# Two-layer image state-space block with selective scans in four directions

A Trainium2 kernel in Tile, and a series of changes to it. Each change is traced through the code, then its result is given.

Each layer normalises the tokens, projects and convolves them, and runs selective scans along rows and columns in both directions before a gated output projection. In `scans`, `units` gives 24 units (`PER`) per entry of `GROUPS`. Iteration `j` issues `stage_B` or `stage_t` for unit `j + 1`, due `begin` calls from `early`, `stage_a(j + 2)`, `stage_b(j)` where `by_rows(j)` holds, `stage_r(j - LAG)`, `stage_s(j)`, `stage_c(j - 1)`, and last the due `steps`. A step of `prelude(k)` with slot s is issued at the end of iteration floor(24(k - 1) + s), or of iteration 0 where that is negative, while a `begin` with that slot is issued earlier in the same iteration. Engine calls go through `Ordered`, which keeps each engine in program order, and most scratch tags, PSUM tag `"v"` among them, have one slot that passes from tile to tile.

## The inputs

The reference program's inputs, by name, type and shape:

~~~text
x: float32 [1, 64, 64, 96]
L0_conv_in_proj_w: float32 [96, 384]
L0_conv_conv_w: float32 [192, 1, 3, 3]
L0_conv_conv_b: float32 [192]
L0_conv_x_proj_w: float32 [192, 38]
L0_conv_dt_proj_w: float32 [6, 192]
L0_conv_dt_proj_b: float32 [192]
L0_conv_A_log: float32 [192, 16]
L0_conv_D_skip: float32 [192]
L0_conv_out_proj_w: float32 [192, 96]
L0_conv_ln_g: float32 [192]
L0_conv_ln_b: float32 [192]
L1_conv_in_proj_w: float32 [384, 96]
L1_conv_conv_w: float32 [192, 1, 3, 3]
L1_conv_conv_b: float32 [192]
L1_conv_x_proj_weight: float32 [4, 38, 192]
L1_conv_dt_projs_weight: float32 [4, 192, 6]
L1_conv_dt_projs_bias: float32 [4, 192]
L1_conv_A_logs: float32 [4, 192, 16]
L1_conv_Ds: float32 [4, 192]
L1_conv_ln_gamma: float32 [192]
L1_conv_ln_beta: float32 [192]
L1_conv_out_proj_w: float32 [96, 192]
~~~

## The kernel

This version passes the check below. Parts that the changes do not touch are left out, as marked.

~~~python
from contextlib import ExitStack
from functools import partial
import concourse.bass as bass
import concourse.tile as tile
from concourse import mybir
from concourse._compat import with_exitstack
from concourse.masks import make_identity
F32 = mybir.dt.float32
BF16 = mybir.dt.bfloat16
AF = mybir.ActivationFunctionType
ALU = mybir.AluOpType
AX = mybir.AxisListType
PSUM = bass.MemoryType.PSUM
DRAM = bass.MemoryType.DRAM
HW = 64
L = HW * HW
DM = 96
DI = 192
NS = 16
NP = NS // 2
RK = 6
TC = 1024
HT = TC // 2
NCH = L // TC
SR = HT // HW
NEAR = 3 * HW
FEWER = ((64, 1, 2), (32, 2, NP))
GONE = -106.0
NB = 96
NX = 2 * NB + 2 * RK
NC = NB + 2 * RK + NS
V_CW, V_CB, V_G, V_B, V_D = 0, 9, 10, 11, 12
NV = 16
HALF = (slice(0, 64), slice(64, 128))
# ... lines 35 to 47 left out
):
    nc = tc.nc
    const = ctx.enter_context(tc.tile_pool(name="const", bufs=1))
    pers = ctx.enter_context(tc.tile_pool(name="pers", bufs=1))
    wts = ctx.enter_context(tc.tile_pool(name="wts", bufs=1))
    swp = ctx.enter_context(tc.tile_pool(name="swp", bufs=1))
    dpool = ctx.enter_context(tc.tile_pool(name="dpool", bufs=1, space=DRAM))
    def table(name):
        tc.keep_in_program_order(nc.scalar.preload_act_table_set(name))
    def load_exp_ln():
        table("natural_log_exp_and_others")
    load_exp_ln()
    ident = const.tile([128, 128], F32, name="ident")
    make_identity(nc, ident)
    pos = const.tile([128, 128], F32, name="pos")
# ... lines 63 to 65 left out
    fold = const.tile([128, 128], F32, name="fold")
    for half in HALF:
        nc.vector.tensor_add(fold[:, half], ident[:, HALF[0]], ident[:, HALF[1]])
    fold2 = const.tile([128, 128], F32, name="fold2")
    nc.vector.tensor_scalar_mul(fold2, fold, 0.5)
    wide = []
    for h in range(2):
        t = const.tile([128, 128], F32, name=f"wide{h}")
# ... lines 74 to 77 left out
    one = const.tile([128, 1], F32, name="one")
    nc.vector.memset(one, 1.0)
    less1 = const.tile([128, 1], F32, name="less1")
    nc.vector.memset(less1, -1.0)
    lneps = const.tile([128, 1], F32, name="lneps")
    nc.vector.memset(lneps, 13.815510557964274)
    eps5 = const.tile([128, 1], F32, name="eps5")
    nc.vector.memset(eps5, 1e-5)
    gav = const.tile([DM, DM], F32, name="gav")
    i3 = const.tile([NB, 32], F32, name="i3")
    nc.vector.tensor_add(i3, ident[0:NB, 0:32], ident[0:NB, 32:64])
    nc.vector.tensor_add(i3, i3, ident[0:NB, 64:96])
    selh = const.tile([NB, NS, 2, 64], BF16, name="selh")
    for h in range(2):
# ... lines 92 to 96 left out
        )
    def pick(d, m):
        return selh[:, NP * d + m].rearrange("p a b -> p (a b)")
    less = const.tile([NB, NB], BF16, name="less")
    nc.vector.tensor_scalar_mul(less, ident[0:NB, 0:NB], -1.0)
    u = [pers.tile([128, L // 2], F32, name=f"u{T}") for T in range(3)]
    y = [pers.tile([128, L // 2], F32, name=f"y{T}") for T in range(3)]
    carry = pers.tile([128, 3, NP], F32, name="carry")
    xs = dpool.tile([DM, L], F32, name="xs")
    szd = [dpool.tile([3, 128, L // 2], F32, name=f"szd{l}") for l in range(2)]
    xp = ExitStack()
    xT = xp.enter_context(tc.tile_pool(name="xT0", bufs=1)).tile([DM + 1, L], F32, name="xT0")
    nc.gpsimd.memset(xT[DM : DM + 1], 1.0)
    ones, xT = xT, xT[0:DM]
    st = [pers.tile([DM, 8, 6], F32, name=f"st{l}") for l in range(2)]
    with tc.tile_pool(name="ld", bufs=8) as ld, tc.tile_pool(
        name="ldp", bufs=4, space=PSUM
    ) as ldp:
        xr = x.rearrange("(g p j) c -> g p j c", p=128, j=4)
        xts = [ld.tile([128, 4, DM], F32, tag="xt", name=f"xt{g}") for g in range(8)]
        for g in range(8):
            (nc.sync if g % 2 == 0 else nc.scalar).dma_start(out=xts[g], in_=xr[g])
        for g in range(8):
            pt = ldp.tile([DM, 4, 128], F32, tag="pt", name=f"pt{g}")
# ... lines 121 to 128 left out
    def columns(t, h, cols):
        return t.rearrange("p (c r w) -> p w c r", c=NCH, w=HW)[:, cols]
    def of_columns(t, h):
        return t.rearrange("p (w c h r) -> p w c h r", c=NCH, h=2, r=SR)[:, :, :, h, :]
    def along(d, t):
        return t[:, ::-1] if d else t
    def scan_weights(l, p, queue):
        D = 1 + l
        lp = 2 * l + p
        w = swp.tile([128, 2, 3, NC], F32, tag=f"xw{p}", name=f"xw{lp}")
        v = swp.tile([128, 2, 3, 128], F32, tag=f"dwb{p}", name=f"dwb{lp}")
        e = swp.tile([128, 2, 3, NS + 1], F32, tag=f"ab{p}", name=f"ab{lp}")
        a = swp.tile([128, 2, 2, 3, NP], F32, tag=f"am{p}", name=f"am{lp}")
# ... lines 142 to 169 left out
    def layer_weights(l, queue):
        w = {"st": st[l], "next": st[1]}
        w["ipw"] = wts.tile([DM, 2 * DI], F32, name=f"ipw{l}")
        queue.dma_start(out=w["ipw"], in_=ipw[l])
        v = w["v"] = wts.tile([128, 3, NV], F32, name=f"v{l}")
        op = w["op"] = wts.tile([128, 3, DM], F32, name=f"op{l}")
# ... lines 176 to 179 left out
        w["ds"] = wts.tile([128, 3], F32, name=f"ds{l}")
# ... lines 181 to 191 left out
    def row_of(rows, m, dst):
        for h, half in enumerate(HALF):
            q = 2 * m + h
            nc.sync.dma_start(
                out=dst[half], in_=rows[q : q + 1, :].to_broadcast(dst[half].shape)
            )
    def both(dst, src, queue=nc.sync):
        for half in HALF:
            for h in range(2):
                queue.dma_start(out=dst[half, ..., h, :], in_=src[HALF[h]])
    class Ordered:
        def __init__(self, engine):
            self.engine = engine
        def __getattr__(self, name):
            op = getattr(self.engine, name)
            return lambda *args, **more: tc.keep_in_program_order(op(*args, **more))
# ... lines 208 to 210 left out
    def near_scans(weights, ds):
        xw, dwb = (v[0] for v in weights[:2])
        WN = 4 * NEAR
        with ExitStack() as sc:
            once = sc.enter_context(tc.tile_pool(name="near", bufs=1, reuse_waits="tile"))
            nb = sc.enter_context(tc.tile_pool(name="nearb", bufs=2, reuse_waits="tile"))
            pps = sc.enter_context(tc.tile_pool(name="nearp", bufs=1, space=PSUM, reuse_waits="tile"))
            dram = sc.enter_context(tc.tile_pool(name="neard", bufs=1, space=DRAM))
            def parts(t):
                return t.rearrange("p (d w) -> p d w", w=NEAR)
            xd = once.tile([128, WN], F32, name="nxd")
            nc.gpsimd.memset(xd[96:128], 1.0)
            steady = once.tile([128, 2, NEAR], F32, name="steady")
# ... lines 224 to 227 left out
            top = once.tile([128, len(kinds), 3, 4], F32, name="top")
            most = once.tile([128, len(kinds) + 1, 3], F32, name="most")
            flag = once.tile([1, 1], mybir.dt.int32, name="flag")
            zeros = once.tile([1, 128], F32, name="zeros")
            nc.gpsimd.memset(zeros, 0.0)
            average = once.tile([128, 3, 128], F32, name="average")
            for T in range(3):
                act.mul(average[:, T], pos, ds[:, T : T + 1])
            def mean(c):
                if c % 2:
                    live["mean"] = pps.tile([128, 2, 512], F32, tag="B", name=f"nm{c}")
# ... lines 239 to 244 left out
            def centre(c):
                s, ps = slice(HT * c, HT * (c + 1)), live.pop(("mean", c))
                for T in range(3):
                    dve.scalar_tensor_tensor(
                        y[T][:, s], u[T][:, s], ds[:, T : T + 1], ps, ALU.mult, ALU.subtract
                    )
            us = S = once.tile([128, 3, 2, 2 * NEAR], F32, name="nus")
            k = NEAR // HW
            for T in range(3):
                ps = pps.tile([128, 2, 512], F32, tag="ymB"[T], name=f"nu{T}")
# ... lines 255 to 273 left out
            pj = pps.tile([128, 2, 512], F32, tag="j", name="npj")[0:NC, :, 0 : 2 * NEAR]
# ... lines 275 to 284 left out
            def stored(what, first):
                kept = {}
                for w in (NEAR, kinds[-1][0]):
                    rows = dram.tile([NS, 4 * w], F32, name=f"n{what}{w}")
# ... lines 289 to 291 left out
            def fetched(what, kept, i):
                n, m0, m1 = kinds[i]
                t = once.tile([128, m1 - m0, 4, n], F32, name=f"n{what}b{n}")
# ... lines 295 to 305 left out
            B = [fetched("B", rows, i) for i in range(len(kinds))]
            cb = [fetched("C", more, i) for i in range(len(kinds))]
            pd = []
            for T in range(3):
                if T == 0:
                    yb = pps.tile([128, 2, 512], F32, tag="y", name="npd0")
                if T == 2:
                    yb = pps.tile([128, 2, 512], F32, tag="m", name="npd2")
# ... lines 314 to 323 left out
            w, ln, t, v, sums = (
                once.tile([128, 3, 2 * NEAR], F32, name=f"n{nm}")
                for nm in ("w", "ln", "t", "v", "sums")
            )
            dt, du = (
                once.tile([128, 3, 2, 2 * NEAR], F32, name=f"n{nm}") for nm in ("dt", "du")
# ... lines 330 to 341 left out
            def across(t, T):
                for h in range(2):
                    sp.dma_start(out=t[HALF[1 - h], T, h, :], in_=t[HALF[h], T, h, :])
# ... lines 345 to 354 left out
            def sums_of(T):
                for h, half in enumerate(HALF):
                    act.copy(S[half, T, h], sums[half, T])
                across(S, T)
            def four(t, T):
                return t[:, T].rearrange("p q (d w) -> p (q d) w", w=NEAR)
            def reach():
# ... lines 362 to 370 left out
                live["most"] = pps.tile([128, 2, 512], F32, tag="j", name="nmost")[0:1, 0, 0:128]
                pe.transpose(live["most"], most[:, len(kinds), 0:1], ident)
            def reached():
                dve.reduce_max(most[0:1, len(kinds), 1:2], live.pop("most"), axis=AX.X)
                dve.tensor_scalar(flag, most[0:1, len(kinds), 1:2], GONE, None, ALU.is_le)
# ... lines 376 to 385 left out
            def operands(j):
                T, ks = units[j]
                long = sum(4 * kinds[i][0] * (kinds[i][2] - kinds[i][1]) for i in ks)
                a, wt, h, hc = live[j] = [
                    nb.tile([128, 1024], F32, tag=nm, name=f"n{nm}{j}", bufs=n)[:, 0:long]
# ... lines 391 to 412 left out
            def inputs(j):
                T, ks = units[j]
                b = live["b", j] = nb.tile([128, 1024], F32, tag="nb", name=f"nb{j}")
# ... lines 416 to 425 left out
            def scan(j):
# ... lines 427 to 429 left out
                b = pps.tile([128, 2, 512], F32, tag="m", name=f"nbw{j}")
# ... lines 431 to 439 left out
            def add(j):
# ... lines 441 to 443 left out
                if first:
                    live["y"] = pps.tile([128, 2, 512], F32, tag="y", name=f"ny{T}")
# ... lines 446 to 489 left out
            def near_mean(T):
                if T == 0:
                    live["mean"] = pps.tile([128, 2, 512], F32, tag="B", name="nmn")[:, 0]
# ... lines 493 to 556 left out
    GROUPS = [
# ... lines 558 to 560 left out
    def far_scans(weights):
        xw, dwb, (am, *_) = (v[0] for v in weights)
        with ExitStack() as sc:
            pre = sc.enter_context(tc.tile_pool(name="fpre", bufs=1))
            mn = sc.enter_context(tc.tile_pool(name="fmn", bufs=2))
            pps = sc.enter_context(tc.tile_pool(name="fps", bufs=1, space=PSUM))
            dram = sc.enter_context(tc.tile_pool(name="fdram", bufs=2, space=DRAM))
            carry = pre.tile([128, 3, NP], F32, name="fcarry")
            sums = pre.tile([128, 3], F32, name="fsums")
            xd = pre.tile([128, TC], F32, name="fxd")
            nc.vector.memset(xd[96:128], 1.0)
            halves = [slice(0, HT), slice(HT, TC)]
            load_exp_ln()
            def chunk(k, p, d, c):
# ... lines 575 to 577 left out
                for T in range(3):
                    ps = pps.tile([128, TC], F32, tag="m", name=f"fu{k}_{T}")
                    for h in range(2):
                        if p == 0:
                            nc.tensor.matmul(
                                ps[:, halves[h]], wide[h], u[T][:, HT * c : HT * (c + 1)],
                                start=True, stop=True,
                            )
                            continue
                        for q, s in enumerate(halves):
                            w0 = cols * c + cols // 2 * q
                            nc.tensor.matmul(
                                of_columns(ps[:, s], h), wide[h],
                                columns(u[T], h, slice(w0, w0 + cols // 2)), start=True, stop=True,
                            )
                    t = pre.tile([128, TC], F32, tag=f"us{T}", name=f"fus{k}_{T}")
                    nc.scalar.copy(t, ps)
                    us.append(t)
                ps = pps.tile([128, TC], F32, tag="m", name=f"fpj{k}")[0:NC]
                for s in halves:
                    for T in range(3):
                        nc.tensor.matmul(
# ... lines 600 to 603 left out
                C = dram.tile([NS, TC], F32, tag="C", name=f"fC{k}")
                nc.sync.dma_start(out=C, in_=xd[NC - NS : NC])
                B3 = pre.tile([NB, TC], BF16, tag="B3", name=f"fB3{k}")
                left = pre.tile([NB, TC], F32, tag="left", name=f"fleft{k}")
                nc.scalar.copy(B3, xd[0:NB])
                for r, of in ((32, xd), (64, xd), (64, left)):
                    q = slice(r, r + 32)
                    nc.gpsimd.tensor_sub(left[q], of[q], B3[q])
                    nc.gpsimd.tensor_copy(B3[q], left[q])
                for T in range(3):
                    ps = pps.tile([128, TC], F32, tag="m", name=f"fpd{k}_{T}")
                    for s in halves:
                        nc.tensor.matmul(
                            ps[:, s], dwb[96 : NC + 1, 0, T, :], xd[96 : NC + 1, s],
                            start=True, stop=True,
                        )
                    w, ln, t, dt, du, S = (
                        pre.tile([128, TC], F32, tag=nm, name=f"f{nm}{k}_{T}")
# ... lines 622 to 638 left out
                    yp = pps.tile([128, TC], F32, tag="y", name=f"fy{k}_{T}")
                    for m in range(NP):
                        cb, a, b, wt, h = (
                            mn.tile([128, TC], F32, tag=nm, name=f"f{nm}{k}_{T}_{m}")
# ... lines 643 to 645 left out
                        B = pps.tile([128, TC], F32, tag="B", name=f"fB{k}_{T}_{m}")
                        for s in halves:
                            nc.tensor.matmul(B[:, s], pick(0, m), B3[:, s], start=True, stop=True)
                        nc.scalar.activation(a, dt, AF.Exp, scale=am[:, 0, 0, T, m : m + 1])
                        nc.scalar.activation(
# ... lines 651 to 659 left out
                        nc.gpsimd.tensor_mul(cb, h, cb)
                        for s in halves:
                            nc.tensor.matmul(
                                yp[:, s], fold2, cb[:, s], start=(m == 0), stop=(m == NP - 1)
                            )
                    for h, half in enumerate(HALF):
                        if p == 0:
                            to, of = y[T][half, HT * c : HT * (c + 1)], yp[half, halves[h]]
                        else:
                            to = columns(y[T][half], h, slice(cols * c, cols * (c + 1)))
                            of = of_columns(yp[half], h)
                        nc.vector.tensor_add(to, of, to)
            for k, (p, d, c) in enumerate(GROUPS):
                chunk(k, p, d, c)
    def scans(weights, pps, ready, later):
        xw, dwb, _ = weights
        class Ordered:
            def __init__(self, engine):
                self.engine = engine
            def __getattr__(self, name):
                op = getattr(self.engine, name)
                return lambda *args, **more: tc.keep_in_program_order(op(*args, **more))
# ... lines 682 to 684 left out
        with ExitStack() as sc:
            pre = sc.enter_context(tc.tile_pool(name="pre", bufs=1, reuse_waits="tile"))
            mn = sc.enter_context(tc.tile_pool(name="mn", bufs=3, reuse_waits="tile"))
            dram = sc.enter_context(tc.tile_pool(name="dram", bufs=3, space=DRAM))
            am = []
            PER = 3 * NP
            LAG = 3
            halves = [slice(0, HT), slice(HT, TC)]
            state = [{} for _ in GROUPS]
            early = []
            xd = pre.tile([128, TC], F32, name="xd")
# ... lines 696 to 700 left out
            room += [(f"duT{e}", [128, 2, 3, 64], F32, 1) for e in range(4)]
            room += [("B3", [NB, TC], BF16, 3)]
            for tag, shape, kind, bufs in room:
                pre.tile(shape, kind, tag=tag, name=f"{tag}room", bufs=bufs)
            def spare(name, tag="v"):
                if tag[0] == "b":
                    return pps.tile([128, TC], F32, tag=tag, name=name)[:, 0:HT]
                return pps.tile([128, HT], F32, tag=tag, name=name)
# ... lines 709 to 711 left out
                def part(o):
                    return lambda s: s.rearrange("p (r two w) -> p r two w", two=2, w=HW)[:, :, o, :]
                return [(v[:, :, 0, :], part(0)), (v[:, :, 1, ::-1], part(1))]
            def chunk(t, c):
                return t[:, HT * c : HT * (c + 1)]
            def prelude(k):
                p, d, c = GROUPS[k]
                me = state[k]
                tags = ("y0", "y1", "y2", "b1", "v") if k == 0 else ("v",) * 5
                def turn(T):
                    t = pre.tile([128, HT // 2], F32, tag="turn", name=f"turn{k}_{T}")
                    v = views(u[T], c)[1][0]
                    t3 = t.rearrange("p (r w) -> p r w", w=HW)
                    act.copy(t3, v)
                    act.copy(v[:, :, ::-1], t3)
                def project(h):
                    ps = me["pj", h] = spare(f"pj{k}_{h}", tags[h])
                    for T in range(3):
                        pe.matmul(
# ... lines 731 to 733 left out
                def projected(h):
                    act.copy(xd[0:NC, halves[h]], me["pj", h][0:NC])
                def first_part(h):
                    if h == 0:
                        me["B3"] = pre.tile([NB, TC], BF16, tag="B3", name=f"B3{k}", bufs=3)
                    act.copy(me["B3"][:, halves[h]], me["pj", h][0:NB])
                def less_part(h):
                    pe.matmul(
                        me["pj", h][0:NB], less, me["B3"][:, halves[h]],
                        start=False, stop=True, skip_group_check=True,
                    )
                def next_part(part, h):
                    q = slice(0, 64 - 32 * part)
                    act.copy(me["B3"][q, halves[h]], me["pj", h][q])
                def rows():
                    me["C"] = dram.tile([NS, TC], F32, tag="C", name=f"C{k}")
                    sp.dma_start(out=me["C"], in_=xd[NC - NS : NC])
                def tokens_B():
                    ps = me["ps"] = spare(f"tB{k}", "v" if k else "b0")
                    for q in range(8):
                        pe.transpose(
# ... lines 755 to 757 left out
                def tokens_B_out():
                    t = me["BT"] = pre.tile([128, 8, NS], F32, tag="BT", name=f"BT{k}", bufs=2)
# ... lines 760 to 764 left out
                def tokens_du(e):
                    ps = me["ps"] = me["tu", e] = spare(
                        f"tu{k}_{e}", "v" if k else ("y2", "y1")[e % 2]
                    )
# ... lines 769 to 773 left out
                def tokens_du_out(e):
                    t = me["duT", e] = pre.tile(
                        [128, 2, 3, 64], F32, tag=f"duT{e}", name=f"duT{k}_{e}"
                    )
                    act.copy(t, me["tu", e][:, 0:384].rearrange("p (b h c) -> p h b c", h=2, c=64))
                def delta(T):
                    def begin():
                        ps = me["pd", T] = spare(f"pd{k}_{T}", tags[2 + T])
                        for h, half in enumerate(HALF):
                            pe.matmul(
                                ps[half], dwb[p][96 : NC + 1, d, T, half],
                                xd[96 : NC + 1, halves[h]], start=True, stop=True,
                            )
                    def new(nm, own):
                        t = me[nm, T] = pre.tile(
                            [128, HT], F32, tag=f"{nm}{T}" if own else nm, name=f"{nm}{k}_{T}"
                        )
                        return t
                    def absolute():
                        act.activation(new("su", True), me["pd", T], AF.Abs)
                    def positive():
                        act.activation(new("sp", True), me["pd", T], AF.Relu)
                    def exponent():
                        act.activation(new("w", False), me["su", T], AF.Exp, scale=-1.0)
                    def logarithm():
                        act.activation(new("ln", False), me["w", T], AF.Ln, bias=one)
                    def plus():
                        act.activation(me["pd", T], me["w", T], AF.Identity, bias=one)
                    def missed():
                        dve.scalar_tensor_tensor(
                            me["w", T], me.pop(("pd", T)), -1.0, me["w", T], ALU.add, ALU.subtract
                        )
                    def found():
                        pool.tensor_sub(me["ln", T], me["ln", T], me["w", T])
                    def whole():
                        pool.tensor_add(me["sp", T], me["sp", T], me["ln", T])
                    def times():
                        pool.tensor_mul(me["su", T], me["sp", T], chunk(u[T], c))
                    def by_scalar():
                        t = mn.tile([128, TC], F32, tag="hc", name=f"wl{T}", bufs=4)
                        w, ln = me["wl", T] = t[:, halves[0]], t[:, halves[1]]
                        tag, n = (("a", 3), ("h", 3), ("hc", 4))[T]
                        t = mn.tile([128, TC], F32, tag=tag, name=f"w1{T}", bufs=n)
                        w1 = me["w1", T] = t[:, halves[0]]
                        act.activation(w, me["pd", T], AF.Abs)
                        act.activation(w, w, AF.Exp, scale=-1.0)
                        act.activation(w1, w, AF.Identity, bias=one)
                        act.activation(ln, w, AF.Ln, bias=one)
                    def by_vector():
                        w, ln = me["wl", T]
                        dve.scalar_tensor_tensor(
                            w, me["w1", T], -1.0, w, ALU.add, ALU.subtract
                        )
                        dve.tensor_sub(ln, ln, w)
                        dve.scalar_tensor_tensor(
                            new("sp", True), me["pd", T], 0.0, ln, ALU.max, ALU.add
                        )
                        dve.tensor_mul(new("su", True), me["sp", T], chunk(u[T], c))
                    if k == 0:
                        return begin, by_scalar, by_vector
                    return [
                        begin, absolute, positive, exponent, logarithm, plus, missed,
                        found, whole, times,
                    ]
                def spread(T):
                    for nm, of in (("dt", "sp"), ("du", "su")):
                        t = me[nm, T] = pre.tile(
                            [128, TC], F32, tag=f"{nm}{T}", name=f"{nm}{k}_{T}"
                        )
                        queue = sp if k or nm == "dt" else pool
                        both(t.rearrange("p (h t) -> p h t", h=2), me[of, T], queue)
# ... lines 845 to 853 left out
                at = {
                    1: ((0, 1, 1.2, 2), (2, 3, 3.2, 4), 3, 4.1, 4.3),
                    2: ((-10.8, -10, -9.4, -9), (-9, -8, -7.4, -7), -8, -6.8, -5.95),
# ... lines 857 to 869 left out
                for T in range(3):
                    o, slots = 4 * T, (-1, -1, -1, 0, 1, 1, 2, 3, 4, 5)
                    if k == 1:
                        o, slots = 3 * T, (5, 5, 5, 6, 6, 6, 7, 8, 8.5 + T // 2, 9 + T // 2)
                    begin, *others = zip((o + slot for slot in slots), delta(T))
                    early.append((PER * (k - 1) + begin[0], begin[1]))
                    steps += others
# ... lines 877 to 884 left out
            ):
                parts = [delta(T) for T in range(3)]
                def softplus(T):
                    parts[T][1]()
                    parts[T][2]()
                    spread(T)
# ... lines 891 to 915 left out
                for h in range(2):
                    next_part(1, h)
                stage_B(0)
                parts[2][1]()
                stage_a(0)
                stage_a(1)
                steps = [(PER - 0.6, parts[2][2]), (PER - 0.5, lambda: spread(2))]
# ... lines 923 to 947 left out
            def product(k, i, e, h, n):
                me = state[k]
                if (h, n) == (0, 0):
                    me["bT", i, e] = mn.tile(
# ... lines 952 to 958 left out
            def in_psum(c, ready):
                r = ready["r", c] = pps.tile([128, HT], F32, tag="y0", name=f"r{c}")
                act.copy(r, chunk(u[0], c))
            def early_norms():
                steps = []
                squares = [chunk(u[T], 0) for T in range(3)]
                for c, lead, at, end in ((3, 0, 3, 9), (2, 4, 9, 15), (1, 12, 15, 21)):
                    me, mean = {}, chunk(u[1], c)
                    def average(me, c, of, T, what):
                        if T == 0:
                            me[what] = spare(f"{what}{c}")
                        pe.matmul(me[what], pos, of[T], start=(T == 0), stop=(T == 2))
                    def keep(me, mean):
                        act.copy(mean, me["em"])
                    def centre(T, c, mean):
                        pool.tensor_sub(chunk(y[T], c), chunk(y[T], c), mean)
                    def square(T, c):
                        act.activation(squares[T], chunk(y[T], c), AF.Square)
                    def root(me, c):
                        act.activation(chunk(u[0], c), me["ev"], AF.Ln, bias=eps5)
                        act.activation(chunk(u[0], c), chunk(u[0], c), AF.Exp, scale=-0.5)
# ... lines 980 to 992 left out
                steps += [(23.2, partial(in_psum, 3, ready))]
                return [(PER * (len(GROUPS) - 1) + at, step) for at, step in steps]
            units = [
                (k, T, 2 * i + odd)
                for k in range(len(GROUPS)) for i in range(NP // 2) for T in range(3)
                for odd in range(2)
            ]
            N = len(units)
            live = {}
            def fetch_c(k, m):
                cb = state[k]["C", m] = mn.tile([128, TC], F32, tag="cb", name=f"cb{k}_{m}")
                for h, half in enumerate(HALF):
                    q = 2 * m + h
                    sp.dma_start(
                        out=cb[half], in_=state[k]["C"][q : q + 1, :].to_broadcast(cb[half].shape)
                    )
            def by_rows(j):
                return j % 2 == 0 or j < 6
            def stage_B(j):
                k, T, m = units[j]
                ps = live["b", j] = pps.tile([128, TC], F32, tag=f"b{j % 2}", name=f"b{j}")
                for s in halves:
                    pe.matmul(
                        ps[:, s], pick(GROUPS[k][1], m), state[k]["B3"][:, s], start=True, stop=True
                    )
            def stage_t(j):
                k, T, m = units[j]
                ps = live["b", j] = pps.tile([128, TC], F32, tag="b1", name=f"b{j}")
                for e in range(4):
                    t = state[k]["bT", m // 2, e]
                    for h in range(2):
                        q = e + 4 * h
# ... lines 1025 to 1028 left out
            def stage_a(j):
                k, T, m = units[j]
                p, d, c = GROUPS[k]
                a = live["a", j] = mn.tile([128, TC], F32, tag="a", name=f"a{j}")
                act.activation(
                    a, state[k]["dt", T], AF.Exp, scale=am[p][:, 0, d, T, m : m + 1]
                )
            def stage_b(j):
                k, T, m = units[j]
                dve.tensor_mul(live["b", j], live["b", j], state[k]["du", T])
            def stage_s(j):
                k, T, m = units[j]
                p, d, c = GROUPS[k]
                h = live["h", j] = mn.tile([128, TC], F32, tag="h", name=f"h{j}")
                first = 0 if d == 0 else NCH - 1
# ... lines 1044 to 1047 left out
            def stage_k(j):
                k, T, m = units[j]
                p, d, c = GROUPS[k]
                if c != (NCH - 1 if d == 0 else 0):
                    act.copy(carry[:, T, m : m + 1], along(d, live["h", j])[:, TC - 1 : TC])
            def stage_c(j):
                k, T, m = units[j]
                hc = live["hc", j] = mn.tile([128, TC], F32, tag="hc", name=f"hc{j}", bufs=4)
                pool.tensor_mul(hc, live.pop(("h", j)), state[k]["C", m])
            def stage_r(j):
                k, T, m = units[j]
                p, d, c = GROUPS[k]
                v = live.pop(("hc", j))
                if m == 0:
                    ps = live["y", T] = pps.tile([128, HT], F32, tag=f"y{T}", name=f"ys{j}")
# ... lines 1063 to 1066 left out
                for h, half in enumerate(HALF):
                    pe.matmul(
                        ps[half], fold[:, 0:64], v[:, halves[h]], start=False, stop=(m == NP - 1)
                    )
            def stage_y(j):
                k, T, m = units[j]
                p, d, c = GROUPS[k]
                if m == NP - 1:
                    ps = live.pop(("y", T))
# ... lines 1076 to 1078 left out
            steps = [
                (PER * (k - 1) + slot, n, step)
                for k in range(len(GROUPS)) for n, (slot, step) in enumerate(prelude(k))
            ]
            steps += [(at, len(steps) + n, step) for n, (at, step) in enumerate(early_norms())]
            steps.sort(key=lambda at: at[:2])
            def unit(step, at):
                if 0 <= at < N:
                    step(at)
            for j in range(N + LAG + 2):
                for ahead, odd in ((4, 0), (1, 1)):
                    k, i = divmod(j + ahead, PER)
                    if i % 6 == 0 and 0 <= k < len(GROUPS):
                        fetch_c(k, i // 3 + odd)
                unit(stage_B if by_rows(j + 1) else stage_t, j + 1)
                while early and early[0][0] < j + 1:
                    early.pop(0)[1]()
                unit(stage_a, j + 2)
                if by_rows(j):
                    unit(stage_b, j)
                unit(stage_r, j - LAG)
                unit(stage_s, j)
                unit(stage_k, j - 1)
                unit(stage_y, j - LAG - 1)
                unit(stage_c, j - 1)
                while steps and steps[0][0] < j + 1:
                    steps.pop(0)[2]()
    def start_y(mul, ds, T, s=slice(0, L // 2)):
        mul(y[T][:, s], u[T][:, s], ds[:, T : T + 1])
    def head(l, xT, w):
        ipw_s, v, ds = w["ipw"], w["v"], w["ds"]
        with ExitStack() as sc:
            cv = sc.enter_context(tc.tile_pool(name=f"cv{l}", bufs=1, reuse_waits="tile"))
            cw = sc.enter_context(tc.tile_pool(name=f"cw{l}", bufs=4, reuse_waits="tile"))
            cvp = sc.enter_context(tc.tile_pool(name=f"cvp{l}", bufs=1, space=PSUM, reuse_waits="tile"))
            pad = [cv.tile([128, NCH, SR + 2, HW + 2], F32, name=f"pad{l}_{b}") for b in range(3)]
# ... lines 1115 to 1119 left out
            diag = cv.tile([128, 9, 128], F32, name=f"diag{l}")
            for k in range(9):
                act.mul(diag[:, k, :], ident, v[:, 2, V_CW + k : V_CW + k + 1])
            gst = cv.tile([DM, 7], F32, name=f"gst{l}")
# ... lines 1124 to 1126 left out
            def room(name, tag):
                return cvp.tile([128, HT], F32, tag=f"p{tag}", name=name)
            small = room(f"pm{l}", 0)
            pe.matmul(small[0:DM, 0:1], gav, gst[:, 0:1], start=True, stop=True)
            dve.tensor_copy(gm, small[0:DM, 0:1])
            dve.tensor_sub(gst[:, 3:4], gst[:, 0:1], gm)
            dve.tensor_mul(gst[:, 3:4], gst[:, 3:4], gst[:, 3:4])
            dve.tensor_add(gst[:, 4:5], gst[:, 3:4], gst[:, 1:2])
            pe.matmul(small[0:DM, 1:2], gav, gst[:, 4:5], start=True, stop=True)
            act.activation(rs, small[0:DM, 1:2], AF.Ln, bias=eps5[0:DM])
            act.activation(rs, rs, AF.Exp, scale=-0.5)
            ws = cv.tile([DM + 1, 2 * DI], F32, name=f"ws{l}")
            low = cv.tile([DM, DM + 1], F32, name=f"low{l}")
            pool.memset(low, 0.0)
            dve.scalar_tensor_tensor(low[:, DM:], gm, -1.0, rs, ALU.mult, ALU.mult)
            offset = room(f"of{l}", 1)[0 : DM + 1, 0 : 2 * DI]
            pe.matmul(offset, low, ipw_s, start=True, stop=True)
            dve.tensor_scalar_mul(ws[0:DM], ipw_s, rs)
            dve.tensor_copy(ws[DM:], offset[DM:])
            live = {}
            def project(b, c):
                ps = live["in", b, c] = room(f"in{l}_{b}_{c}", (c + c // 2) % 2)
                for h, half in enumerate(HALF):
                    g = 2 * c + h
                    pe.matmul(
                        ps[half], ws[:, 64 * b : 64 * b + 64], xT[:, g * 512 : (g + 1) * 512],
                        start=True, stop=True,
                    )
            def padded(b, c):
# ... lines 1156 to 1168 left out
            def gate(b, c):
                ps = live["z", b, c] = room(f"z{l}_{b}_{c}", c % 2)
                for h, half in enumerate(HALF):
                    g = 2 * c + h
                    pe.matmul(
                        ps[half], ws[:, DI + 64 * b : DI + 64 * b + 64],
                        xT[:, g * 512 : (g + 1) * 512], start=True, stop=True,
                    )
            def gated(b, c):
                sz = cw.tile([128, HT], F32, tag="sz", name=f"sz{l}_{b}_{c}", bufs=8)
                act.activation(sz, live.pop(("z", b, c)), AF.Silu)
                sp.dma_start(out=szd[l][b, :, HT * c : HT * (c + 1)], in_=sz)
            taps = [(i, j) for i in (1, 0, 2) for j in range(3)]
            def weight(b, i, j):
                k = V_CW + 3 * i + j
                return v[:, b, k : k + 1]
            def source(b, s, i, j):
                return pad[b][:, s, i : i + SR, j : j + HW]
            def silu(b, cut, of):
                act.activation(
                    u[b][:, cut].rearrange("p (c r w) -> p c r w", r=SR, w=HW), of(), AF.Silu,
                    bias=v[:, b, V_CB : V_CB + 1],
                )
            def whole(of):
                return live.pop(of).rearrange("p (c r w) -> p c r w", c=1, w=HW)
# ... lines 1194 to 1201 left out
            def tap_dve(b, c, k):
                i, j = taps[k]
                o, n = i * W2 + j, 1 if b == 2 else 2
                if k == 0:
                    live["acc", b, c] = cvp.tile(
# ... lines 1207 to 1216 left out
            def tap_act(b, c, k):
                t = cw.tile(
# ... lines 1219 to 1223 left out
            def tap_pool(b, c, k):
                acc = live["sum", b, c, 0]
                pool.tensor_add(acc, acc, live.pop(("tap", b, c, k)))
            steps = []
            def at(t, step, *args):
                steps.append((t, len(steps), partial(step, *args)))
# ... lines 1230 to 1279 left out
    def centre_all():
        with tc.tile_pool(name="fmean", bufs=2, space=PSUM) as ps:
            for c in range(NCH):
                cut = slice(HT * c, HT * (c + 1))
                pm = ps.tile([128, HT], F32, tag="m", name=f"fm{c}")
# ... lines 1285 to 1288 left out
    def tail(l, w, xT):
        op, v = w["op"], w["v"]
        with ExitStack() as sc:
            fin = sc.enter_context(tc.tile_pool(name=f"fin{l}", bufs=3, reuse_waits="tile"))
            fps = sc.enter_context(tc.tile_pool(name=f"fps{l}", bufs=2, space=PSUM, reuse_waits="tile"))
            order = range(NCH - 1, -1, -1)
            sz, live = {}, {}
            for c in order:
                for T in range(3):
                    t = sz[c, T] = fin.tile(
# ... lines 1299 to 1303 left out
            def at(c):
                return slice(HT * c, HT * (c + 1))
            def squares(c):
                for T in range(3):
                    sq = live["sq", c, T] = fin.tile([128, HT], F32, tag=f"sq{T}", name=f"sq{l}_{c}_{T}")
                    act.activation(sq, y[T][:, at(c)], AF.Square)
            def variance(c):
                pv = live["v", c] = fps.tile([128, HT], F32, tag="v", name=f"v_{l}_{c}")
                for T in range(3):
                    pe.matmul(pv, pos, live.pop(("sq", c, T)), start=(T == 0), stop=(T == 2))
            def root(c):
                low = live["low", c] = fin.tile([128, HT], F32, tag="low", name=f"low{l}_{c}")
                r = live["r", c] = fps.tile([128, HT], F32, tag="r", name=f"r{l}_{c}", bufs=1)
# ... lines 1317 to 1319 left out
            def result(c, T):
                q = live["g", c, T] = fin.tile([128, HT], F32, tag=f"g{T}", name=f"g{l}_{c}_{T}")
                return q, v[:, T, V_G : V_G + 1], v[:, T, V_B : V_B + 1]
            def gated(c, T):
                g, gain, bias = result(c, T)
                q = fps.tile([128, HT], F32, tag="q", name=f"q{l}_{c}_{T}", bufs=1)
# ... lines 1326 to 1329 left out
            def pool_gated(c, T):
                q, gain, bias = result(c, T)
                pool.tensor_mul(q, y[T][:, at(c)], live["low", c])
                act.activation(q, q, AF.Identity, bias=bias, scale=gain)
                pool.tensor_mul(q, q, sz[c, T])
            def project(c):
                po = live["o", c] = fps.tile([DM, 2, HT], F32, tag="o", name=f"o{l}_{c}")
# ... lines 1337 to 1369 left out
    def last_tail(w, xT, pps, ready):
        op, v = w["op"], w["v"]
        with ExitStack() as sc:
            fin = sc.enter_context(tc.tile_pool(name="fin1", bufs=1, reuse_waits="tile"))
# ... lines 1374 to 1376 left out
            def cut(c):
                return slice(HT * c, HT * (c + 1))
            for c in order:
                for T in blocks:
                    sz[c, T] = fin.tile([128, HT], F32, tag=f"sz{c}{T}", name=f"szt{c}_{T}")
# ... lines 1382 to 1386 left out
            def gain(T):
                return v[:, T, V_G : V_G + 1]
            def bias(T):
                return v[:, T, V_B : V_B + 1]
            def centre(T):
                dve.tensor_sub(y[T][:, cut(0)], y[T][:, cut(0)], live["mean"])
            def square(T):
                sq = live["sq", T] = fin.tile([128, HT], F32, tag=f"sq{T}", name=f"sq{T}")
                act.activation(sq, y[T][:, cut(0)], AF.Square)
            def variance():
                ps = live["var"] = pps.tile([128, HT], F32, tag="v", name="var0")
                for T in blocks:
                    pe.matmul(ps, pos, live["sq", T], start=(T == 0), stop=(T == 2))
            def root(c):
                r = live["r", c] = pps.tile([128, HT], F32, tag="y0", name=f"r{c}")
# ... lines 1402 to 1404 left out
                low = live["low"] = fin.tile([128, HT], F32, tag="low", name="low")
# ... lines 1406 to 1408 left out
            def result(c, T):
                q = live["g", c, T] = fin.tile(
                    [128, HT], F32, tag=f"g{T}", name=f"g{c}_{T}", bufs=3
                )
                return q
            def scaled(c, T):
                if c == 3:
                    if T != 1:
                        live["q3"] = pps.tile([128, TC], F32, tag="b1", name=f"q{c}{T}")
                    q = live["q3"][:, cut(T % 2)]
                else:
                    q = pps.tile([128, HT], F32, tag=f"y{1 + T % 2}", name=f"q{c}{T}")
# ... lines 1421 to 1424 left out
            def gated(c, T):
                dve.scalar_tensor_tensor(
                    result(c, T), live["q", c, T], bias(T), sz[c, T], ALU.add, ALU.mult
                )
            def pool_scaled(c, T):
                pool.tensor_mul(
                    result(c, T), y[T][:, cut(c)], u[0][:, cut(c)] if c else live["low"]
                )
            def affine(c, T):
                q = live["g", c, T]
                act.activation(q, q, AF.Identity, bias=bias(T), scale=gain(T))
            def pool_gated(c, T):
                q = live["g", c, T]
                pool.tensor_mul(q, q, sz[c, T])
            def project(c):
                po = pps.tile([128, TC], F32, tag=f"b{1 - c % 2}", name=f"o{c}")[0:DM]
# ... lines 1441 to 1447 left out
            def add(c):
                for h in range(2):
                    s = cut(2 * c + h)
                    dve.tensor_add(xT[:, s], live["o", c][:, h], xT[:, s])
            def tokens(c):
                for h in range(2):
                    g = 2 * c + h
                    pt = pps.tile([128, HT], F32, tag="y0" if g == 1 else "v", name=f"t{g}")
# ... lines 1456 to 1459 left out
                    ob = fin.tile([128, 4, DM], F32, tag="ob", name=f"ob{g}", bufs=4)
# ... lines 1461 to 1513 left out
    def look_ahead():
        ahead["w"] = layer_weights(1, sp)
        ahead["sw"] = [scan_weights(1, 1, sp)]
    def look_further():
        ahead["sw"] = [scan_weights(1, 0, sp)] + ahead["sw"]
    for l in range(2):
# ... lines 1520 to 1523 left out
        if l:
            sums = ctx.enter_context(
                tc.tile_pool(name="pps", bufs=1, space=PSUM, reuse_waits="tile")
# ... lines 1527 to 1537 left out
        xT = xp.enter_context(tc.tile_pool(name=f"xT{l + 1}", bufs=1, reuse_waits="tile")).tile(
# ... lines 1539 to 1592 left out
def kernel(**inputs):
# ... lines 1594 to 1598 left out
    for name, v in _packed(inputs).items():
        v = np.ascontiguousarray(v)
        arrays[f"in_{name}_dram"] = v
        args.append(
            nc.dram_tensor(
# ... lines 1604 to 1606 left out
    args.append(nc.dram_tensor("out_0_dram", (L, DM), F32, kind="ExternalOutput").ap())
# ... lines 1608 to 1612 left out
~~~

## The check

Each version is built for the chip and then run in the instruction-level simulator with its race detector on. The run must end, and the outputs must be finite and agree with the reference within bounds. A version can fail by a data race (a PSUM bank conflict among them), a semaphore race, a deadlock, NaN or inf, wrong values, a read of memory that it has not written, or a refusal by the build. The simulator fills memory that was never written with NaN and refuses most reads of bytes that still belong to an earlier tile. Tile gives a tile its slot at its first write; tiles of one tag take their slots in the order in which the code first writes them, while other ready work may be reordered; a deadlock over slots is found when the kernel is built.

## Change 1, to the kernel above

~~~diff
--- before.py
+++ after.py
@@ -852,7 +852,7 @@
                 if (p, d) == (1, 0):
                     steps += [(-17 + T, lambda T=T: turn(T)) for T in range(3)]
                 at = {
-                    1: ((0, 1, 1.2, 2), (2, 3, 3.2, 4), 3, 4.1, 4.3),
+                    1: ((2, 3, 3.2, 4), (4, 5, 5.2, 6), 5, 6.1, 6.3),
                     2: ((-10.8, -10, -9.4, -9), (-9, -8, -7.4, -7), -8, -6.8, -5.95),
                 }.get(k, ((-13, -12, -11, -10), (-10, -9, -8, -7), -9, -6.8, -5.95))
                 for h in range(2):
@@ -870,7 +870,7 @@
                 for T in range(3):
                     o, slots = 4 * T, (-1, -1, -1, 0, 1, 1, 2, 3, 4, 5)
                     if k == 1:
-                        o, slots = 3 * T, (5, 5, 5, 6, 6, 6, 7, 8, 8.5 + T // 2, 9 + T // 2)
+                        o, slots = 2 * T, (7, 7, 7, 8, 8, 8, 8.5, 9, 9.5, 10)
                     begin, *others = zip((o + slot for slot in slots), delta(T))
                     early.append((PER * (k - 1) + begin[0], begin[1]))
                     steps += others
@@ -919,6 +919,12 @@
                 parts[2][1]()
                 stage_a(0)
                 stage_a(1)
+                stage_B(1)
+                warm = spare("warm", "y0")
+                for n in range(14):
+                    pe.matmul(
+                        warm, pick(GROUPS[0][1], 0), state[0]["B3"][:, halves[n % 2]], start=True, stop=True
+                    )
                 steps = [(PER - 0.6, parts[2][2]), (PER - 0.5, lambda: spread(2))]
                 for e in range(4):
                     o = PER + 1 + e // 2
@@ -1090,7 +1096,8 @@
                     k, i = divmod(j + ahead, PER)
                     if i % 6 == 0 and 0 <= k < len(GROUPS):
                         fetch_c(k, i // 3 + odd)
-                unit(stage_B if by_rows(j + 1) else stage_t, j + 1)
+                if j:
+                    unit(stage_B if by_rows(j + 1) else stage_t, j + 1)
                 while early and early[0][0] < j + 1:
                     early.pop(0)[1]()
                 unit(stage_a, j + 2)
~~~

This change delays the projection, `rows` and `tokens_B` steps of `prelude(1)`, starts its `delta` steps at 7 with a spacing of 2, issues `stage_B(1)` ahead of the unit loop in place of its call at `j` of 0, and adds 14 matmuls into `warm`. Two things are to be checked: whether `warm` takes tag `"y0"` after the last reader of `pj0_0` and frees it for `ys0`, and whether every tag `"v"` tile of `prelude(1)` is fully read before its successor's first write.

For `k == 0` the printed `tags` put `pj0_0` in `"y0"` of `pps`, which has `bufs=1`. Its last reader, `next_part(1, 0)`, stands in `prelude(0)` ahead of `stage_B(0)`, and `warm` is first written after that. The 14 matmuls read `selh` and the finished `B3`. Nothing reads `warm`, so its release depends on those matmuls alone. `ys0` is first written in `stage_r(0)` at `j` of 3, issued after them. The slot passes from `pj0_0` to `warm` to `ys0`.

In `"v"`, `parts[2][2]` reads `pd0_2` at -0.6. Half 0 then uses 2 to 4 and half 1 uses 4 to 6; list position puts half 0 first at 4. `tB1` uses 6.1 and 6.3. `begin` runs at 7, 9 and 11, and `missed` at 8.5, 10.5 and 12.5, one iteration before the next `begin`. `pj2_0` starts at 24 - 10.8 = 13.2. Each `tu1_` tile takes products of all three `T`, and the last `times` moves from 16 to 14 while the `tu1_` slots stay. Each holder is read out before its successor. `times` for `T` of 0 moves from 9 to 10, and the unmoved `spread(0)` comes later still: issued on `sp` ahead of `fetch_c(0, 5)` of iteration 11, its wait for `stage_a(19)` to leave `"dt0"` would already close a circle, through `h13` and `a16`, in the kernel above.

Verdict: it passes the check.

Result: the version passed the check.

## Change 2, to the kernel above

~~~diff
--- before.py
+++ after.py
@@ -852,7 +852,7 @@
                 if (p, d) == (1, 0):
                     steps += [(-17 + T, lambda T=T: turn(T)) for T in range(3)]
                 at = {
-                    1: ((0, 1, 1.2, 2), (2, 3, 3.2, 4), 3, 4.1, 4.3),
+                    1: ((2, 3, 3.2, 4), (4, 5, 5.2, 6), 5, 6.1, 6.3),
                     2: ((-10.8, -10, -9.4, -9), (-9, -8, -7.4, -7), -8, -6.8, -5.95),
                 }.get(k, ((-13, -12, -11, -10), (-10, -9, -8, -7), -9, -6.8, -5.95))
                 for h in range(2):
~~~

This change moves the projection, `rows` and `tokens_B` steps of `prelude(1)` two units later and leaves the `delta` slots as they were. Two things are to be checked: whether `projected(1)` has filled its half of `xd` before `begin` for `pd1_0` reads it, and whether every access to `pj1_1` in tag `"v"` is issued before the first write of `pd1_0`.

The second tuple now gives half 1 the slots 4, 5, 5.2 and 6. `project(1)` writes `pj1_1` at the end of iteration 4, and its readers, `projected(1)` first, come in the steps of iterations 5 and 6. `begin` for `pd1_0` keeps slot 5 and sits in `early`, which iteration 5 drains before its steps. So `begin` reads `xd[96 : NC + 1, halves[1]]` ahead of the copy that fills it with chunk 1. Stale values are one fault, but the build meets the other first.

Tag `"v"` has one slot. The first write of `pd1_0` waits until `pj1_1` is released, and that needs every access to it. `less_part(1)` is a matmul on `pj1_1` issued behind `begin` on the ordered tensor engine. `projected(1)` overwrites the `xd` half that `begin` reads, so it waits for `begin` too. `begin` waits for `pj1_1`, and `pj1_1` waits for `begin`.

Behind `begin` stands `stage_r(2)`. `hc2` to `hc5` keep all four `"hc"` slots, so `hc6` cannot start. The build deadlocks.

Verdict: it deadlocks.

Result: the version deadlocked.

~~~text
DeadlockException: Deadlock detected!
Tile pd1_0_11023 (needed by I-11024, InstMatmult from kernel.py::681) is waiting for a slot of tag 'v' of pool 'pps' (bufs=1); all of that tag's slots are held by pj1_1_11008.
Tile hc6_11108 (needed by I-11109, InstTensorTensor from kernel.py::681) is waiting for a slot of tag 'hc' of pool 'mn' (bufs=4); all of that tag's slots are held by hc2_10981, hc3_11005, hc4_11036, hc5_11072.
If the tiles on a line above must be live at the same time, raise bufs= for their tag or give some of them another tag.
  line 1608, in kernel: with tile.TileContext(nc) as tc:
~~~

## Change 3, on top of change 1

~~~diff
--- before.py
+++ after.py
@@ -852,7 +852,7 @@
                 if (p, d) == (1, 0):
                     steps += [(-17 + T, lambda T=T: turn(T)) for T in range(3)]
                 at = {
-                    1: ((2, 3, 3.2, 4), (4, 5, 5.2, 6), 5, 6.1, 6.3),
+                    1: ((0, 1, 1.2, 2), (2, 3, 3.2, 4), 3, 4.1, 4.3),
                     2: ((-10.8, -10, -9.4, -9), (-9, -8, -7.4, -7), -8, -6.8, -5.95),
                 }.get(k, ((-13, -12, -11, -10), (-10, -9, -8, -7), -9, -6.8, -5.95))
                 for h in range(2):
~~~

This change moves the projection, `rows` and `tokens_B` steps of `prelude(1)` two units earlier and keeps the `delta` slots that start at 7. Two things are to be checked: whether all reads of chunk 0's values in `xd` precede the write by `projected(0)` of `prelude(1)`, and whether `pd0_2`, `pj1_0`, `pj1_1`, `tB1` and `pd1_0` hold tag `"v"` one after another.

`projected(0)` of `prelude(1)` is at slot 1, the end of iteration 1. `parts[2][1]()` reads `pd0_2` before the loop, so that tile's `begin` is earlier. `stage_a(0)` before the loop and `stage_a(2)` at `j` of 0 need `dt` of `T` 0 and 1, so those `begin` calls are earlier too. `stage_c(0)` at `j` of 1, ahead of that iteration's steps, needs `C` rows fetched after `rows`. `tokens_B` of chunk 0 has not moved, and 1 is the slot `projected(0)` has in the kernel above, where a later read would have taken chunk 1's columns. All chunk 0 reads come first.

In `"v"`, `parts[2][2]` reads `pd0_2` at -0.6, ahead of `project(0)` at 0 in the sorted list. Half 0 spans 0 to 2 and half 1 spans 2 to 4, with half 0 listed first at the tie. `tB1` is written at 4.1 and copied out at 4.3, both in iteration 4. `begin` for `pd1_0` has slot 7 and runs in iteration 7. The five tiles hold the slot one after another.

Verdict: it passes the check.

Result: the version passed the check.

## Change 4, on top of change 1

~~~diff
--- before.py
+++ after.py
@@ -1096,8 +1096,7 @@
                     k, i = divmod(j + ahead, PER)
                     if i % 6 == 0 and 0 <= k < len(GROUPS):
                         fetch_c(k, i // 3 + odd)
-                if j:
-                    unit(stage_B if by_rows(j + 1) else stage_t, j + 1)
+                unit(stage_B if by_rows(j + 1) else stage_t, j + 1)
                 while early and early[0][0] < j + 1:
                     early.pop(0)[1]()
                 unit(stage_a, j + 2)
~~~

This change removes the `if j:` guard, so the loop calls `stage_B(1)` at `j` of 0 in addition to the call before the loop. Two things are to be checked: whether the first tile under tag `"b1"`, which has no reader, gives up its slot to the second, and whether `stage_b(1)` and `stage_s(1)` use the tile that `live["b", 1]` last names, fully written.

Each call of `stage_B(1)` draws a tile under tag `"b1"` and writes it with two matmuls, one per entry of `halves`. The first call stands in `prelude(0)`, the second at `j` of 0. A tile is released once all its accessors are done, and the first tile has only its two matmuls. The second call's matmuls are issued behind them on the tensor engine, where the Trainium skill, page "TensorE: Matmul & The Clock Gate", says matmuls complete in program order. Nothing issued after the second call is needed for the release, so no circle forms and the slot is given up.

`live["b", j] = pps.tile(...)` replaces the entry, so after `j` of 0 the key `("b", 1)` names the second tile. Its matmuls cover columns 0 to 511 and 512 to 1023 with `start=True, stop=True`, so all 1024 columns are written from the same `pick` and the same `B3`. `stage_b(1)` and `stage_s(1)` come in iteration 1 and look the tile up by that key. `stage_B(3)` takes `"b1"` next, in iteration 2, after both.

Verdict: it passes the check.

Result: the version passed the check.

## Change 5, on top of change 4

~~~diff
--- before.py
+++ after.py
@@ -852,7 +852,7 @@
                 if (p, d) == (1, 0):
                     steps += [(-17 + T, lambda T=T: turn(T)) for T in range(3)]
                 at = {
-                    1: ((2, 3, 3.2, 4), (4, 5, 5.2, 6), 5, 6.1, 6.3),
+                    1: ((0, 1, 1.2, 2), (2, 3, 3.2, 4), 3, 4.1, 4.3),
                     2: ((-10.8, -10, -9.4, -9), (-9, -8, -7.4, -7), -8, -6.8, -5.95),
                 }.get(k, ((-13, -12, -11, -10), (-10, -9, -8, -7), -9, -6.8, -5.95))
                 for h in range(2):
@@ -870,7 +870,7 @@
                 for T in range(3):
                     o, slots = 4 * T, (-1, -1, -1, 0, 1, 1, 2, 3, 4, 5)
                     if k == 1:
-                        o, slots = 2 * T, (7, 7, 7, 8, 8, 8, 8.5, 9, 9.5, 10)
+                        o, slots = 3 * T, (5, 5, 5, 6, 6, 6, 7, 8, 8.5 + T // 2, 9 + T // 2)
                     begin, *others = zip((o + slot for slot in slots), delta(T))
                     early.append((PER * (k - 1) + begin[0], begin[1]))
                     steps += others
~~~

This change moves the projection steps of `prelude(1)` two units earlier and gives its `delta` steps slots from 5 with a spacing of 3. Two things are to be checked: whether `pj1_1` and `tB1` have been fully read before `pd1_0` takes tag `"v"`, and whether the two `stage_B(1)` calls leave one complete tile in `"b1"` for `stage_b(1)`.

Half 1 now has slots 2, 3, 3.2 and 4, and `tB1` has 4.1 and 4.3. All are below 5, so `while steps and steps[0][0] < j + 1` has issued them by the end of iteration 4. `begin` for `pd1_0` has slot 5 in `early`; the test `early[0][0] < j + 1` is 5 < 5 at `j` of 4 and first holds at `j` of 5. So `pj1_1` and `tB1` have no access left when `pd1_0` takes `"v"`. Later, `missed` at 7 and 10 precedes `begin` at 8 and 11, and `missed` at 13 sorts ahead of `project(0)` of `prelude(2)` at 13.2.

The loop still calls `stage_B(1)` at `j` of 0 after the call in `prelude(0)`. The first `"b1"` tile has two matmuls and no reader, so it is released when they finish, and the second call follows them on the same engine. The second call writes both 512-column halves and rebinds `live["b", 1]`. `stage_b(1)` at `j` of 1 therefore multiplies one complete tile.

Verdict: it passes the check.

Result: the version passed the check.
